# A change to a kernel

A Trainium2 kernel in raw Bass. Each change is traced through the code before it is run; then its result is given, and at the end why.

## The kernel

This version passes the check below. Parts that the changes do not touch are left out, as marked.

~~~python
from contextlib import ExitStack
import concourse.bass as bass
from concourse import mybir
F32 = mybir.dt.float32
BF16 = mybir.dt.bfloat16
I32 = mybir.dt.int32
ALU = mybir.AluOpType
ACT = mybir.ActivationFunctionType
AX = mybir.AxisListType
EPS = 1e-5
Q_PART = (0, 1, 2, 0, 1, 0)
K_PART = (0, 0, 0, 1, 1, 2)
SLOTS = len(Q_PART)
def perceiver_block(nc, x, ctx, mask, w_q, w_k, w_v, w_o, a_wqT, a_wkT, a_wvT, w_exp, b_exp, w_up,
                    up_bias, w_down, w_conT, bias_cols, bias_rows, out, q_scratch, q_full, row_scratch):
    B, S, D = x.shape
    KEYS = ctx.shape[1]
    H, DK = 16, 8
    KT = KEYS // 128
    PAIRS = H // 2
    G = B * PAIRS
    STEPS = KT // 2
    CHUNKS = KEYS // 512
    HID = w_exp.shape[1]
    HB = HID // 128
    STAGES = w_up.shape[0]
    ROWS = 16 * SLOTS
    MROWS = 3
    assert S == 128 and D == 128 and STEPS == 8 and CHUNKS == 4 and HB == 4
    with ExitStack() as es:
        def sb(name, shape, dt=F32):
            return es.enter_context(nc.sbuf_tensor(name, shape, dt))
        def psum(name, shape):
            return es.enter_context(nc.psum_tensor(name, shape, F32))
        def sem(name):
            return es.enter_context(nc.semaphore(name))
# ... lines 37 to 49 left out
        ident = sb("ident", [128, 128])
        identb = sb("identb", [128, 128], BF16)
        ones_rows = sb("ones_rows", [MROWS, KEYS // 2])
        cols = sb("cols", [128, 5])
        abq_s = sb("abq_s", [128, 1])
        rows = sb("rows", [128, 4, D])
        out_bias = sb("out_bias", [128, D])
        wq_sb, wk_sb, wv_sb, wo_sb = (sb(n, [128, D]) for n in ("wq_sb", "wk_sb", "wv_sb", "wo_sb"))
        aq_sb, ak_sb, av_sb = (sb(n, [128, D]) for n in ("aq_sb", "ak_sb", "av_sb"))
        ctx_sb = sb("ctx_sb", [128, KT, D])
        ctxT = sb("ctxT", [128, KEYS])
        kparts = sb("kparts", [128, 3, KEYS], BF16)
        krest = sb("krest", [128, 2, 512])
        kstack = sb("kstack", [128, 2, PAIRS, KEYS], BF16)
        qstack = sb("qstack", [128, B, PAIRS, 2 * S], BF16)
        vt = sb("vt", [128, 2, KT, H, DK + 1])
# ... lines 66 to 97 left out
        BLOCK = 32
        BLOCKS, INNER = HID // BLOCK, BLOCK.bit_length() - 1
# ... lines 100 to 118 left out
        ps_b = psum("ps_b", [128, 3, 512])
# ... lines 120 to 122 left out
        in_ctx = [sem(f"in_ctx{c}") for c in range(CHUNKS)]
# ... lines 124 to 131 left out
        dve = sem("dve_chain")
        pool = sem("pool_chain")
        act = sem("act_chain")
        consts = sem("consts")
        var_ready, rstd_ready, xn_ready, xnT_ps, xnT_ready, q_ps, qpair_ready = map(
            sem, ("var_ready", "rstd_ready", "xn_ready", "xnT_ps", "xnT_ready", "q_ps", "qpair_ready"))
        ctxT_ps, ctxT_ready, k_ps, k1_ready, k2_ready, k3_ready, v_ps, v_ready = map(
            sem, ("ctxT_ps", "ctxT_ready", "k_ps", "k1_ready", "k2_ready", "k3_ready", "v_ps", "v_ready"))
        a_ps, a_max, b_ps, p_ready, pv_done = map(sem, ("a_ps", "a_max", "b_ps", "p_ready", "pv_done"))
        negmax_ready, mparts_ready, m_ps, m_ready = map(sem, ("negmax_ready", "mparts_ready", "m_ps", "m_ready"))
        oT_ready, o_ps, osum_ready, att_ready, o_clear = map(sem, ("oT_ready", "o_ps", "osum_ready", "att_ready", "o_clear"))
        tail_ps, tail_sb, t_var, t_rs, t_xn_ready, s_max_ready, row_sums = map(
            sem, ("tail_ps", "tail_sb", "t_var", "t_rs", "t_xn_ready", "s_max_ready", "row_sums"))
        up_ready, up_b_ready, down_ready, up_ps, up_bps, up_bcol_ready, gelu_ready, dn_tps, w_dn_ready, dn_ps, y_ready = map(
# ... lines 146 to 154 left out
        def chain_of(eng, s):
            n = [0]
            def link(ins, wait=True):
                n[0] += 1
                ins.then_inc(s, 1)
                if wait:
                    eng.wait_ge(s, n[0])
            return link
        LAG = 2
        AHEAD = 2
        PREP = [(what, c) for c in range(CHUNKS) for what in ("turn", "k")] + [("v", c) for c in range(CHUNKS)]
        PREP_AT = {0: ("turn", 0), 2: ("turn", 1), 4: ("v", 0), 6: ("v", 1), 8: ("turn", 2), 14: ("turn", 3),
                   48: ("v", 2), 50: ("v", 3), 22: ("k", 0), 26: ("k", 1), 30: ("k", 2), 34: ("k", 3)}
        EARLY = {2: ("turn", 0), 3: ("turn", 1), 4: ("turn", 2), 5: ("turn", 3), 8: ("v", 0), 9: ("v", 1)}
        PREP_FIRST = {0: ("v", 2), 4: ("v", 3), 22: ("k", 0), 26: ("k", 1), 30: ("k", 2), 34: ("k", 3)}
        TAIL = ["turn_att", "project", "turn_x1", "qkv", "scores", "turn_p", "self_out", "turn_x2"]
        TAIL_AT = dict(zip((10, 12, 20, 38, 41, 44, 46, 54), TAIL))
        FFN_AT = {50: ("ffn", 0, "bias", 0), 52: ("ffn", 0, "down", 0)}
        def misc_task(g, k):
            b, p = divmod(g, PAIRS)
            at = STEPS * p + k
            prep_at = PREP_AT if b else PREP_FIRST
            if b + 1 < B and at in prep_at:
                return ("prep", b + 1) + prep_at[at]
            if b > 0 and at in TAIL_AT:
                return "tail", b - 1, TAIL_AT[at], 0
            if b == B - 1:
                return FFN_AT.get(at)
            return None
        SEARCH_AT = (48, 53, 57, 60)
        def ahead(g, k):
            if g == 0:
                return [(AHEAD - 1) * STEPS + 2 * k, (AHEAD - 1) * STEPS + 2 * k + 1]
            return [STEPS * (g + AHEAD) + k] if g + AHEAD < G else []
        def at(g, k, step):
            return STEPS * (g % PAIRS) + k == step
        def read_of(task):
            kind, b, what, c = task
            if kind == "ffn":
                return (up_bcol_ready if what == "bias" else w_dn_ready), 1
            if kind == "prep":
                if what == "k" and b >= B:
                    return g_k_ready, CHUNKS * (b - B) + c + 1
                return {"turn": ctxT_ready, "k": k2_ready, "v": v_ready}[what], CHUNKS * b + c + 1
            return tail_sb, len(TAIL) * b + TAIL.index(what) + 1
        MISC = (ps_m[:], ps_b[:, 2, :])
        bank, before = {}, {}
        last = [(v_ready, CHUNKS), (v_ready, CHUNKS)]
        for t_ in ([("prep", 1) + early_ for early_ in EARLY.values()]
                   + [misc_task(g_, k_) for g_ in range(G) for k_ in range(STEPS)]):
# ... lines 205 to 207 left out
                last[bank[t_]] = read_of(t_)
        second_free = last[1]
        for t_ in ([("tail", B - 1, what_, 0) for what_ in TAIL]
                   + [t_ for b_ in range(B, 2 * B) for t_ in [("prep", b_) + prep_ for prep_ in PREP]
                      + [("tail", b_, what_, 0) for what_ in TAIL]]):
            bank[t_] = 0
            before[t_] = last[0] if t_[:3] != ("prep", B, PREP[0][0]) or t_[3] != PREP[0][1] else (y_ready, B)
            last[0] = read_of(t_)
        PHASES = ((0, 1), (1, B))
        WARM, KEEP = 16, 8
        K_BANK = (ps_a[:, 0, :], ps_a[:, 1, :], ps_o[:, 1, :], ps_b[:, 1, :])
        V_BANK = (ps_m[:], ps_b[:, 0, :], ps_b[:, 2, :], ps_m[:])
        def k_loaded(b, p):
            if p < PAIRS - 2:
                return k_in[p], 16 * SLOTS * (b + 1)
            return (k_in[p], 16 * SLOTS * b) if b else (k_in_pool[p - PAIRS + 2], 16 * SLOTS)
        FFN_PHASES = ((0, B - 1), (B - 1, B))
        DOWN_BANK = (ps_o[:, 0, :], ps_o[:, 1, :], ps_a[:, 1, :], ps_m[:])
        def up_bank(j):
            return ps_b[:, j, :] if j < 3 else ps_a[:, 0, :]
        def g_bank(c):
            return ps_a[:, c, :] if c < 2 else ps_b[:, c - 2, :]
        def masked(eng):
            eng.wait_ge(flag_ready, 1)
            return eng.If(eng.value_load(flag[:], min_val=0, max_val=1) == 1)
        block = es.enter_context(nc.Block())
        @block.sync
        def _(sp):
            sp.dma_start(x_sb[:, 0, :], x[0]).then_inc(in_x, 16)
            sp.dma_start(ctx_sb[:, 0:4, :], ctx[0, 0:512, :].rearrange("(t k) d -> k t d", k=128)).then_inc(in_ctx[0], 16)
            sp.dma_start(wq_sb[:], w_q).then_inc(in_wq, 16)
            sp.dma_start(x_sb[:, 1:B, :], x[1:B].rearrange("b s d -> s b d")).then_inc(in_x1, 16)
            sp.dma_start(wk_sb[:], w_k).then_inc(in_wk, 16)
            sp.dma_start(cols[:], bias_cols).then_inc(in_wk, 16)
            for c in range(1, CHUNKS):
                sp.dma_start(ctx_sb[:, 4 * c:4 * c + 4, :],
                             ctx[0, 512 * c:512 * c + 512, :].rearrange("(t k) d -> k t d", k=128)).then_inc(in_ctx[c], 16)
            sp.dma_start(wv_sb[:], w_v).then_inc(in_wv, 16)
            sp.wait_ge(consts, 3)
            for buf in range(2):
                sp.dma_start(kstack[ROWS:ROWS + MROWS, buf, :, :].bitcast(F32),
                             ones_rows[:].unsqueeze(1).broadcast_to([MROWS, PAIRS, KEYS // 2])).then_inc(ones_in, 16)
            def load_q(b):
                for s in range(SLOTS):
                    sp.dma_start(qstack[16 * s:16 * s + 16, b, :, :],
                                 q_scratch[:, Q_PART[s], b, :].rearrange("(p r) c -> r p c", r=16)).then_inc(q_in[b], 16)
            def load_k(b, p, slots=range(SLOTS)):
                for s in slots:
                    sp.dma_start(kstack[16 * s:16 * s + 16, b % 2, p, :],
                                 kparts[16 * p:16 * p + 16, K_PART[s], :]).then_inc(k_in[p], 16)
            def load_ctx(b, c):
                sp.wait_ge(ctxT_ps, CHUNKS * (b - 1) + c + 1)
                sp.dma_start(ctx_sb[:, 4 * c:4 * c + 4, :],
                             ctx[b % B, 512 * c:512 * c + 512, :].rearrange("(t k) d -> k t d", k=128)).then_inc(in_ctx[c], 16)
            sp.wait_ge(qpair_ready, 2)
            sp.dma_start(q_scratch[:, :, 0, :], qpair[:, :, 0, :, :].rearrange("p i h s -> p i (h s)")).then_inc(q_out0, 16)
            sp.wait_ge(q_out0, 16)
            load_q(0)
            sp.wait_ge(k1_ready, CHUNKS)
            load_k(0, 0, range(0, 3))
            sp.wait_ge(k2_ready, CHUNKS)
            load_k(0, 0, range(3, 5))
            sp.wait_ge(k3_ready, CHUNKS)
            load_k(0, 0, range(5, 6))
            for c in range(CHUNKS):
# ... lines 273 to 282 left out
            for b in range(1, B):
                load_q(b)
            for dst, src in ((wo_sb, w_o), (aq_sb, a_wqT), (ak_sb, a_wkT), (av_sb, a_wvT)):
                sp.dma_start(dst[:], src).then_inc(in_tail, 16)
            for b in range(1, B):
                if b + 1 < B:
                    for c in range(CHUNKS):
                        load_ctx(b + 1, c)
                sp.wait_ge(k3_ready, CHUNKS * (b + 1))
                for p in range(PAIRS):
                    if b >= 2:
                        sp.wait_ge(b_ps, STEPS * ((b - 2) * PAIRS + p + 1))
                    load_k(b, p)
            for b in range(B):
                sp.wait_ge(b_ps, STEPS * (PAIRS * (B - 1) + b))
                sp.dma_start(mask_sb[:, b, :], mask[b, 0]).then_inc(mask_in, 16)
            def store(turn):
                for b in range(B):
                    sp.wait_ge(y_ready, B * turn + b + 1)
                    sp.dma_start(out[b], y_sb[:, b, :]).then_inc(y_out, 16)
                sp.wait_ge(y_out, 16 * B * (turn + 1))
            store(0)
            with masked(sp):
                sp.dma_start(g_q, q_full).then_inc(g_in_q, 16)
                for b in range(B):
                    for c in range(CHUNKS):
                        load_ctx(B + b, c)
                    if b >= 1:
                        sp.wait_ge(g_mask_read, b)
                    sp.dma_start(g_mask.bitcast(I32), mask[b, 0]).then_inc(g_in_mask, 16)
                store(1)
        @block.gpsimd
        def _(gp):
            link = chain_of(gp, pool)
            link(nc.gpsimd.memset(ident[:], 0.0))
            link(nc.gpsimd.affine_select(out=ident[:], in_=ident[:], compare_op=ALU.not_equal, fill=1.0, base=0,
                                         pattern=[[-1, 128]], channel_multiplier=1))
            nc.gpsimd.tensor_copy(identb[:], ident[:]).then_inc(consts, 1)
            nc.gpsimd.memset(neg_half[:], -0.5).then_inc(consts, 1)
            nc.gpsimd.memset(ones_rows[:], 1.0019378662109375).then_inc(consts, 1)
# ... lines 323 to 328 left out
            def split_third(b, c):
                n = CHUNKS * b + c
                gp.wait_ge(k2_ready, n + 1)
                sl = slice(512 * c, 512 * c + 512)
                nc.gpsimd.tensor_tensor(kparts[:, 2, sl], krest[:, c % 2, :], kparts[:, 1, sl],
                                        ALU.subtract).then_inc(k3_ready, 1)
            def split_max(g):
                i = g % 2
                gp.wait_ge(negmax_ready, g + 1)
                if g >= 2:
                    gp.wait_ge(m_ps, g - 1)
                link(nc.gpsimd.tensor_copy(mparts[:, i, :, 0], negmax[:, i, :]))
                link(nc.gpsimd.tensor_tensor(mrest[:, i, :], negmax[:, i, :], mparts[:, i, :, 0], ALU.subtract))
                link(nc.gpsimd.tensor_copy(mparts[:, i, :, 1], mrest[:, i, :]))
                nc.gpsimd.tensor_tensor(mparts[:, i, :, 2], mrest[:, i, :], mparts[:, i, :, 1],
                                        ALU.subtract).then_inc(mparts_ready, 1)
            def load_stage(n):
                src = w_up[n] if n < STAGES else w_down[2 * STAGES - 1 - n]
                gp.dma_start(stage_w[:, n % 2, :], src.partition_broadcast(128)).then_inc(in_stage[n % 2], 16)
# ... lines 348 to 387 left out
            PARTS = [("blocks", 0)] + [("up", n) for n in range(INNER)]
# ... lines 389 to 391 left out
            def power(i):
                gp.wait_ge(t_var, i + 1)
                nc.gpsimd.tensor_tensor(t_rstd[:], t_mom[:, 1:2], neg_half[:, 0:1], ALU.pow).then_inc(t_rs, 1)
            def load_k(p):
                for s in range(SLOTS):
                    gp.dma_start(kstack[16 * s:16 * s + 16, 0, p, :],
                                 kparts[16 * p:16 * p + 16, K_PART[s], :]).then_inc(k_in_pool[p - PAIRS + 2], 16)
# ... lines 399 to 405 left out
            for g in range(G):
# ... lines 407 to 409 left out
                if g == 0:
                    gp.dma_start(up_y[:, 0, :], w_exp).then_inc(in_ffn, 16)
                    gp.dma_start(down_y[:, STAGES % 2, :], w_conT).then_inc(in_ffn, 16)
                    gp.dma_start(block_y[:, 0, :], b_exp.rearrange("o (p c) -> (o p) c", p=BLOCKS)).then_inc(in_ffn, 16)
                    gp.dma_start(block_w[:], w_up[0:INNER, :].rearrange("s (p c) -> p s c", p=BLOCKS)).then_inc(in_ffn, 16)
                    gp.dma_start(ub_row[:], up_bias).then_inc(in_ffn, 16)
                    load_stage(0)
# ... lines 417 to 434 left out
        def _(act_e):
            link = chain_of(act_e, act)
            def take(task, src):
                kind, b, what, c = task
                n = CHUNKS * b + c
                sl = slice(512 * c, 512 * c + 512)
                if what == "turn":
                    act_e.wait_ge(ctxT_ps, n + 1)
                    nc.scalar.copy(ctxT[:, sl], src).then_inc(ctxT_ready, 1)
                elif what == "k" and b >= B:
                    act_e.wait_ge(k_ps, n + 1)
                    nc.scalar.activation(g_kT[:, sl], src, ACT.Identity, bias=cols[:, 1:2]).then_inc(g_k_ready, 1)
                elif what == "v" and b >= B:
                    act_e.wait_ge(v_ps, n + 1)
                    nc.scalar.copy(g_v[:, sl], src).then_inc(v_ready, 1)
                elif kind == "ffn":
                    return
                elif what == "k":
                    act_e.wait_ge(k_ps, n + 1)
                    if b == 0:
                        act_e.wait_ge(in_wk, 32)
                    elif c == 0:
                        for p in range(PAIRS):
                            act_e.wait_ge(*k_loaded(b - 1, p))
                    nc.scalar.activation(kparts[:, 0, sl], src, ACT.Identity, bias=cols[:, 1:2]).then_inc(k1_ready, 1)
                elif what == "v":
                    act_e.wait_ge(v_ps, n + 1)
                    if b >= 2:
                        act_e.wait_ge(pv_done, STEPS * PAIRS * (b - 1))
                    nc.scalar.copy(vt[:, b % 2, 4 * c:4 * c + 4, :, 0:DK],
                                   src.rearrange("p (t h d) -> p t h d", t=4, h=H)).then_inc(v_ready, 1)
                else:
                    if what in ("project", "self_out"):
                        return
                    act_e.wait_ge(tail_ps, len(TAIL) * b + TAIL.index(what) + 1)
                    if what == "turn_att":
                        nc.scalar.activation(attT[:], src[:, 0:S], ACT.Identity, bias=cols[:, 2:3]).then_inc(tail_sb, 1)
                    elif what == "turn_x1":
                        nc.scalar.copy(t_xnT[:], src[:, 0:S]).then_inc(tail_sb, 1)
                    elif what == "qkv":
                        link(nc.scalar.activation(s_qT[:], src[:, 0:S], ACT.Identity, bias=abq_s[:], scale=float(D) ** -0.5), wait=False)
                        link(nc.scalar.activation(s_kT[:], src[:, S:2 * S], ACT.Identity, bias=cols[:, 4:5]), wait=False)
                        nc.scalar.copy(s_v[:], src[:, 2 * S:2 * S + D]).then_inc(tail_sb, 1)
                    elif what == "scores":
                        act_e.wait_ge(s_max_ready, b + 1)
                        nc.scalar.activation(s_p[:], src[:, 0:S], ACT.Exp, bias=s_negmax[:],
                                             accum_out=s_sum[:]).then_inc(tail_sb, 1)
                    elif what == "turn_p":
                        nc.scalar.copy(s_pT[:], src[:, 0:S]).then_inc(tail_sb, 1)
                    elif what == "turn_x2":
                        nc.scalar.copy(f_xnT[:, S * (b % B):S * (b % B) + S], src[:, 0:S]).then_inc(tail_sb, 1)
            def exp_step(u):
                act_e.wait_ge(b_ps, u + 1)
                if u >= 4:
                    act_e.wait_ge(pv_done, u - 3)
                nc.scalar.activation(probs[:, u % 4, :], ps_b[:, u % 2, :], ACT.Exp).then_inc(p_ready, 1)
            def take_outputs(g):
                act_e.wait_ge(pv_done, STEPS * (g + 1))
                if g >= 2:
                    act_e.wait_ge(o_ps, g - 1)
                nc.scalar.copy(oT[:, g % 2, :], ps_o[:, g % 2, 0:S]).then_inc(oT_ready, 1)
            def place_max(g):
                act_e.wait_ge(m_ps, g + 1)
                nc.scalar.copy(qstack[ROWS:ROWS + MROWS, g // PAIRS, g % PAIRS, :],
                               ps_o[ROWS:ROWS + MROWS, g % 2, 256:384].bitcast(BF16)).then_inc(m_ready, 1)
            def take_xn(i):
                b0, b1 = PHASES[i]
                act_e.wait_ge(xnT_ps, i + 1)
                nc.scalar.copy(xnT[:, S * b0:S * b1], ps_m[:, S * b0:S * b1]).then_inc(xnT_ready, 1)
            take(("prep", 0, "turn", 0), ps_b[:, 0, :])
            take_xn(0)
            for c in range(CHUNKS):
                if c + 1 < CHUNKS:
                    take(("prep", 0, "turn", c + 1), ps_b[:, (c + 1) % 3, :])
                take(("prep", 0, "k", c), K_BANK[c])
                if c == 2:
                    take_xn(1)
            link(nc.scalar.mul(abq_s[:], cols[:, 3:4], float(D) ** -0.5))
            for c in range(CHUNKS):
                take(("prep", 0, "v", c), V_BANK[c])
# ... lines 515 to 528 left out
            def tail(b):
                for what in TAIL:
                    take(("tail", b, what, 0), ps_m[:])
            def hidden(turn, i):
                b0, b1 = FFN_PHASES[i]
                sl = slice(S * b0, S * b1)
                act_e.wait_ge(up_bcol_ready, 1)
                for j in range(HB):
                    act_e.wait_ge(up_ps, HB * (2 * turn + i) + j + 1)
                    nc.scalar.activation(f_h[:, j, sl], up_bank(j)[:, sl], ACT.Gelu,
                                         bias=up_bcol[:, j:j + 1]).then_inc(gelu_ready, 1)
            def last_tail(turn):
                for what in TAIL:
                    if what == "self_out":
                        hidden(turn, 0)
                    take(("tail", B * turn + B - 1, what, 0), ps_m[:])
                hidden(turn, 1)
# ... lines 546 to 563 left out
        def _(ve):
            link = chain_of(ve, dve)
            def norm_stats(src, st, mom, done):
                link(nc.vector.bn_stats(st, src))
                link(nc.vector.bn_aggr(mom, st))
                nc.vector.tensor_scalar_add(mom[:, 1:2], mom[:, 1:2], EPS).then_inc(done, 1)
            def split_k(b, c, src):
                n = CHUNKS * b + c
                sl = slice(512 * c, 512 * c + 512)
                ve.wait_ge(k1_ready, n + 1)
                if n >= 2:
                    ve.wait_ge(k3_ready, n - 1)
                link(nc.vector.scalar_tensor_tensor(out=krest[:, c % 2, :], in0=src, scalar=cols[:, 1:2],
                                                    in1=kparts[:, 0, sl], op0=ALU.add, op1=ALU.subtract))
                nc.vector.tensor_copy(kparts[:, 1, sl], krest[:, c % 2, :]).then_inc(k2_ready, 1)
            def chunk_max(ua):
                g, k = divmod(ua, STEPS)
                ve.wait_ge(a_ps, ua + 1)
                nc.vector.tensor_reduce(smax[:, g % 2, k // CHUNKS, k % CHUNKS:k % CHUNKS + 1], ps_a[:, ua % 2, :],
                                        AX.X, ALU.max).then_inc(a_max, 1)
            def row_max(g):
                ve.wait_ge(a_max, STEPS * (g + 1))
                if g >= 2:
                    ve.wait_ge(mparts_ready, g - 1)
                nc.vector.tensor_reduce(negmax[:, g % 2, :], smax[:, g % 2, :, :], AX.X, ALU.max,
                                        negate=True).then_inc(negmax_ready, 1)
            def sum_outputs(g):
                ve.wait_ge(o_ps, g + 1)
                src = ps_o[:, g % 2, 128:256].rearrange("q (e h r) -> q h r e", e=2, h=2)[:, :, 0:DK + 1, :]
                nc.vector.tensor_reduce(osum[:, (g // PAIRS) % 2, g % PAIRS, :, :], src, AX.X, ALU.add).then_inc(osum_ready, 1)
            def normalise(b):
                if b < B:
                    ve.wait_ge(osum_ready, PAIRS * (b + 1))
                if b >= 1:
                    ve.wait_ge(tail_ps, len(TAIL) * (b - 1) + 1)
                i = b % 2
                link(nc.vector.reciprocal(rsum[:, i, :, :], osum[:, i, :, :, DK]))
                nc.vector.tensor_tensor(att[:].rearrange("q (p h d) -> q p h d", p=PAIRS, h=2), osum[:, i, :, :, 0:DK],
                                        rsum[:, i, :, :].unsqueeze(3).broadcast_to([128, PAIRS, 2, DK]),
                                        ALU.mult).then_inc(att_ready, 1)
            def take(task, src):
                kind, b, what, c = task
                if what == "k" and b < B:
                    split_k(b, c, src)
                    return
                if kind == "ffn":
                    if what == "bias":
                        ve.wait_ge(up_bps, 1)
                        nc.vector.tensor_copy(up_bcol[:], src[:, 0:HB]).then_inc(up_bcol_ready, 1)
                    else:
                        ve.wait_ge(dn_tps, 1)
                        nc.vector.tensor_copy(xnT[:], src).then_inc(w_dn_ready, 1)
                    return
                if kind == "prep" or what not in ("project", "scores", "self_out"):
                    return
                if what == "self_out":
                    ve.wait_ge(tail_sb, len(TAIL) * b + TAIL.index("scores") + 1)
                    link(nc.vector.reciprocal(s_rsum[:], s_sum[:]))
                ve.wait_ge(tail_ps, len(TAIL) * b + TAIL.index(what) + 1)
                if what == "project":
                    nc.vector.tensor_tensor(x1[:], src[:, 0:D], xo_sb[:, b % B, :], ALU.add).then_inc(tail_sb, 1)
                    ve.wait_ge(tail_sb, len(TAIL) * b + TAIL.index(what) + 1)
                    norm_stats(x1[:], t_stats[:], t_mom[:], t_var)
                    link(nc.vector.tensor_tensor(x1v[:], x1[:], rows[:, 1, :], ALU.add), wait=False)
                elif what == "scores":
                    nc.vector.tensor_reduce(s_negmax[:], src[:, 0:S], AX.X, ALU.max, negate=True).then_inc(s_max_ready, 1)
                elif what == "self_out":
                    nc.vector.scalar_tensor_tensor(out=x2[:, b % B, :], in0=src[:, 0:D], scalar=s_rsum[:], in1=x1v[:],
                                                   op0=ALU.mult, op1=ALU.add).then_inc(tail_sb, 1)
                    ve.wait_ge(tail_sb, len(TAIL) * b + TAIL.index(what) + 1)
                    norm_stats(x2[:, b % B, :], t_stats[:], t_mom[:], t_var)
            def tail_norm(b, second):
                ve.wait_ge(t_rs, 2 * b + second + 1)
                nc.vector.tensor_scalar(t_xn[:], x2[:, b % B, :] if second else x1[:], t_mom[:, 0:1], t_rstd[:],
                                        ALU.subtract, ALU.mult).then_inc(t_xn_ready, 1)
            def search_mask(b):
                ve.wait_ge(mask_in, 16 * B)
                nc.vector.tensor_reduce(mask_min[:, b:b + 1], mask_sb[:, b, :], AX.X, ALU.min,
                                        apply_absolute_value=True).then_inc(mask_read, 1)
            def lowest_mask():
                ve.wait_ge(mask_read, B)
                nc.vector.tensor_reduce(mask_low[:], mask_min[:], AX.X, ALU.min).then_inc(low_ready, 1)
            def set_flag():
                ve.wait_ge(low_ps, 1)
                nc.vector.tensor_reduce(flag_f[:], ps_o[0:1, 0, 0:128], AX.X, ALU.min).then_inc(low_read, 1)
                ve.wait_ge(low_read, 1)
                nc.vector.tensor_scalar(flag[:], flag_f[:], 0.0, None, ALU.is_equal).then_inc(flag_ready, 1)
            def split_q(i):
                b0, b1 = PHASES[i]
                sl = slice(S * b0, S * b1)
                ve.wait_ge(q_ps, i + 1)
                link(nc.vector.tensor_scalar(qf[:, sl], ps_o[:, 0, sl], cols[:, 0:1], float(DK) ** -0.5, ALU.add, ALU.mult))
                link(nc.vector.tensor_copy(qparts[:, 0, sl], qf[:, sl]))
                link(nc.vector.tensor_tensor(qrest[:, sl], qf[:, sl], qparts[:, 0, sl], ALU.subtract))
                link(nc.vector.tensor_copy(qparts[:, 1, sl], qrest[:, sl]))
                link(nc.vector.tensor_tensor(qparts[:, 2, sl], qrest[:, sl], qparts[:, 1, sl], ALU.subtract))
                for j in range(2):
                    nc.vector.tensor_scalar(qpair[:, :, b0:b1, j, :], qparts[:, :, sl].rearrange("p i (b s) -> p i b s", s=S),
                                            parity[:, j:j + 1], None, ALU.mult).then_inc(qpair_ready, 1)
            def norm_x(i):
                b0, b1 = PHASES[i]
                ve.wait_ge(rstd_ready, i + 1)
                for b in range(b0, b1):
                    nc.vector.tensor_scalar(xn[:, b, :], x_sb[:, b, :], moments[:, b, 0:1], rstd[:, b:b + 1],
                                            ALU.subtract, ALU.mult).then_inc(xn_ready, 1)
            def stats_x(i):
                b0, b1 = PHASES[i]
                ve.wait_ge((in_x, in_x1)[i], 16)
                for b in range(b0, b1):
                    link(nc.vector.bn_stats(stats[:, b, :], x_sb[:, b, :]), wait=(b == b1 - 1))
                for b in range(b0, b1):
                    link(nc.vector.bn_aggr(moments[:, b, :], stats[:, b, :]), wait=(b == b1 - 1))
                nc.vector.tensor_scalar_add(moments[:, b0:b1, 1], moments[:, b0:b1, 1], EPS).then_inc(var_ready, 1)
# ... lines 677 to 720 left out
            def tail(b):
                for what in TAIL:
                    if what in ("turn_x1", "turn_x2"):
                        tail_norm(b, what == "turn_x2")
                    take(("tail", b, what, 0), ps_m[:])
                    if (b, what) == (B - 1, "project"):
                        lowest_mask()
                    if (b, what) == (B - 1, "qkv"):
                        set_flag()
            def result(turn):
                if turn == 0:
                    ve.wait_ge(down_ready, 1)
                link(nc.vector.tensor_tensor(x2b[:], x2[:], out_bias[:].unsqueeze(1).broadcast_to([128, B, D]), ALU.add))
                for b in range(B):
                    ve.wait_ge(dn_ps, B * turn + b + 1)
                    nc.vector.tensor_tensor(y_sb[:, b, :], DOWN_BANK[b][:, 0:D], x2b[:, b, :], ALU.add).then_inc(y_ready, 1)
            tail(B - 1)
            result(0)
            with masked(ve):
# ... lines 740 to 742 left out
                for b in range(B):
# ... lines 744 to 747 left out
                    LINKS = 2 * CHUNKS
# ... lines 749 to 770 left out
        def _(pe):
            def put(task, dst):
                kind, b, what, c = task
                n = CHUNKS * b + c
                if what == "bias":
                    pe.wait_ge(up_b_ready, 1)
                    for j in range(HB):
                        ins = nc.tensor.matmul(dst[:, j:j + 1], up_b[:, 128 * j:128 * j + 128], ident[0:1, 0:1],
                                               start=True, stop=True)
                    ins.then_inc(up_bps, 1)
                elif what == "down":
                    pe.wait_ge(down_ready, 1)
                    for j in range(HB):
                        ins = nc.tensor.transpose(dst[:, 128 * j:128 * j + 128], down_y[:, 0, 128 * j:128 * j + 128], ident[:])
                    ins.then_inc(dn_tps, 1)
                elif what == "turn":
                    pe.wait_ge(in_ctx[c], 16 * (b + 1))
                    for t in range(4):
                        ins = nc.tensor.transpose(dst[:, 128 * t:128 * t + 128], ctx_sb[:, 4 * c + t, :], ident[:])
                    ins.then_inc(ctxT_ps, 1)
                elif what == "k":
                    pe.wait_ge(ctxT_ready, n + 1)
                    pe.wait_ge(in_wk, 32)
                    nc.tensor.matmul(dst, wk_sb[:], ctxT[:, 512 * c:512 * c + 512], start=True, stop=True).then_inc(k_ps, 1)
                elif what == "v":
                    pe.wait_ge(ctxT_ready, n + 1)
                    pe.wait_ge(in_wv, 16)
                    for t in range(4):
                        key = 512 * c + 128 * t
                        ins = nc.tensor.matmul(dst[:, 128 * t:128 * t + 128], ctxT[:, key:key + 128], wv_sb[:],
                                               start=True, stop=True)
                    ins.then_inc(v_ps, 1)
                elif what == "turn_att":
                    pe.wait_ge(att_ready, b + 1)
                    nc.tensor.transpose(dst[:, 0:S], att[:], ident[:]).then_inc(tail_ps, 1)
                elif what == "project":
                    pe.wait_ge(in_tail, 64)
                    nc.tensor.matmul(dst[:, 0:D], attT[:], wo_sb[:], start=True, stop=True).then_inc(tail_ps, 1)
                elif what in ("turn_x1", "turn_x2"):
                    pe.wait_ge(t_xn_ready, 2 * b + 1 + (what == "turn_x2"))
                    nc.tensor.transpose(dst[:, 0:S], t_xn[:], ident[:]).then_inc(tail_ps, 1)
                elif what == "qkv":
                    nc.tensor.matmul(dst[:, 0:S], aq_sb[:], t_xnT[:], start=True, stop=True)
                    nc.tensor.matmul(dst[:, S:2 * S], ak_sb[:], t_xnT[:], start=True, stop=True)
                    nc.tensor.matmul(dst[:, 2 * S:2 * S + D], t_xnT[:], av_sb[:], start=True, stop=True).then_inc(tail_ps, 1)
                elif what == "scores":
                    nc.tensor.matmul(dst[:, 0:S], s_qT[:], s_kT[:], start=True, stop=True).then_inc(tail_ps, 1)
                elif what == "turn_p":
                    nc.tensor.transpose(dst[:, 0:S], s_p[:], ident[:]).then_inc(tail_ps, 1)
                elif what == "self_out":
                    nc.tensor.matmul(dst[:, 0:D], s_pT[:], s_v[:], start=True, stop=True).then_inc(tail_ps, 1)
            def put_misc(task):
                pe.wait_ge(*before[task])
                if task[0] == "tail" and task[2] != TAIL[0]:
                    pe.wait_ge(tail_sb, len(TAIL) * task[1] + TAIL.index(task[2]))
                put(task, MISC[bank[task]])
            def scores_by_query(ua):
                g, k = divmod(ua, STEPS)
                b, p = divmod(g, PAIRS)
                if k == 0:
                    pe.wait_ge(*k_loaded(b, p))
                    pe.wait_ge(q_in[b], 16 * SLOTS)
                if ua >= 2:
                    pe.wait_ge(a_max, ua - 1)
                h, c = divmod(k, CHUNKS)
                nc.tensor.matmul(ps_a[:, ua % 2, :], qstack[0:ROWS, b, p, S * h:S * h + S],
                                 kstack[0:ROWS, b % 2, p, 512 * c:512 * c + 512], start=True, stop=True).then_inc(a_ps, 1)
# ... lines 838 to 871 left out
            def turn_outputs(g):
                pe.wait_ge(oT_ready, g + 1)
                if g + 2 < G:
                    pe.wait_ge(m_ready, g + 3)
                nc.tensor.transpose(ps_o[:, g % 2, 128:256], oT[:, g % 2, :], ident[:]).then_inc(o_ps, 1)
            def turn_max(g):
                pe.wait_ge(mparts_ready, g + 1)
                if g >= 2:
                    pe.wait_ge(oT_ready, g - 1)
                for h in range(2):
                    ins = nc.tensor.transpose(ps_o[ROWS:ROWS + MROWS, g % 2, 256 + 64 * h:320 + 64 * h].bitcast(BF16),
                                              mparts[:, g % 2, h, :], identb[:])
                ins.then_inc(m_ps, 1)
            def turn_xn(i):
                for b in range(*PHASES[i]):
                    pe.wait_ge(xn_ready, b + 1)
                    ins = nc.tensor.transpose(ps_m[:, S * b:S * b + S], xn[:, b, :], ident[:])
                ins.then_inc(xnT_ps, 1)
            def project_q(i):
                sl = slice(S * PHASES[i][0], S * PHASES[i][1])
                pe.wait_ge(xnT_ready, i + 1)
                nc.tensor.matmul(ps_o[:, 0, sl], wq_sb[:], xnT[:, sl], start=True, stop=True).then_inc(q_ps, 1)
            def keep_clock(n, dst=ps_b[:, 0, 0:64]):
                for i in range(n):
                    nc.tensor.transpose(dst.bitcast(BF16), identb[:], identb[:])
            pe.wait_ge(consts, 1)
            keep_clock(WARM)
            put(("prep", 0, "turn", 0), ps_b[:, 0, :])
            turn_xn(0)
            keep_clock(KEEP, ps_a[:, 1, 0:64])
            pe.wait_ge(in_wq, 16)
            project_q(0)
            put(("prep", 0, "k", 0), K_BANK[0])
            put(("prep", 0, "turn", 1), ps_b[:, 1, :])
            put(("prep", 0, "turn", 2), ps_b[:, 2, :])
            put(("prep", 0, "k", 1), K_BANK[1])
            pe.wait_ge(ctxT_ready, 1)
            put(("prep", 0, "turn", 3), ps_b[:, 0, :])
            put(("prep", 0, "k", 2), K_BANK[2])
            turn_xn(1)
            put(("prep", 0, "k", 3), K_BANK[3])
            project_q(1)
            for c in range(CHUNKS):
                if c == 1:
                    pe.wait_ge(ctxT_ready, CHUNKS)
                if c == 3:
                    pe.wait_ge(v_ready, 1)
                put(("prep", 0, "v", c), V_BANK[c])
            pe.wait_ge(k2_ready, CHUNKS)
            pe.wait_ge(v_ready, CHUNKS)
            keep_clock(2 * WARM)
            for ua in range((AHEAD - 1) * STEPS):
# ... lines 924 to 952 left out
            def tail(b):
                for what in TAIL:
                    put_misc(("tail", b, what, 0))
            def up(turn, i, j):
                b0, b1 = FFN_PHASES[i]
                pe.wait_ge(tail_sb, len(TAIL) * (B * turn + b1))
                if (turn, i) == (0, 0):
                    pe.wait_ge(*((p_ready, STEPS * G), (p_ready, STEPS * G), second_free, (a_max, STEPS * G))[j])
                nc.tensor.matmul(up_bank(j)[:, S * b0:S * b1], up_y[:, STAGES % 2, 128 * j:128 * j + 128],
                                 f_xnT[:, S * b0:S * b1], start=True, stop=True).then_inc(up_ps, 1)
            def down(turn, b):
                i = int(b == B - 1)
                pe.wait_ge(w_dn_ready, 1)
                pe.wait_ge(gelu_ready, HB * (2 * turn + i + 1))
                if (turn, b) == (0, 0):
                    pe.wait_ge(low_read, 1)
                for j in range(HB):
                    ins = nc.tensor.matmul(DOWN_BANK[b][:, 0:D], f_h[:, j, S * b:S * b + S], w_dn[:, j, :],
                                           start=(j == 0), stop=(j == HB - 1))
                ins.then_inc(dn_ps, 1)
# ... lines 973 to 988 left out
            with masked(pe):
                for b in range(B):
# ... lines 991 to 994 left out
                    with pe.Fori(0, H) as h:
                        n = h + H * b + 1
                        pe.wait_ge(g_qh_ready, n)
                        for c in range(CHUNKS):
                            ins = nc.tensor.matmul(g_bank(c), g_qh, g_kT[:, 512 * c:512 * c + 512], start=True, stop=True)
                        ins.then_inc(g_s_ps, 1)
                        pe.wait_ge(g_p_ready, n)
                        for t in range(KT):
                            ins = nc.tensor.transpose(g_bank(t // 4)[:, 128 * (t % 4):128 * (t % 4) + 128],
                                                      g_s[:, 128 * t:128 * t + 128], ident[:])
                        ins.then_inc(g_pT_ps, 1)
                        pe.wait_ge(g_pT_ready, n)
                        for t in range(KT):
                            ins = nc.tensor.matmul(ps_m[:, 0:DK], g_pT[:, 128 * t:128 * t + 128],
                                                   g_v[:, bass.ds(h * DK + D * t, DK)], start=(t == 0), stop=(t == KT - 1))
                        ins.then_inc(g_o_ps, 1)
                    pe.wait_ge(g_o_read, 2 * H * (b + 1))
                    if b < B - 1:
                        tail(B + b)
                last_tail(1)
def kernel(**inputs):
    import numpy as np
    import concourse.bacc as bacc
    from concourse.bass_utils import run_bass_kernel_spmd
    def arr(name):
        return np.asarray(inputs[name])
    def flat(a):
        return a.reshape(1, -1)
    arrays = {
        "x": arr("x"),
        "ctx": arr("ctx_1024"),
        "mask": arr("mask_Bx1xSxS2_if1"),
        "w_q": arr("L0_xattn_Wq"), "w_k": arr("L0_xattn_Wk"), "w_v": arr("L0_xattn_Wv"), "w_o": arr("L0_xattn_Wo"),
        "a_wqT": arr("L0_attn_wq").T, "a_wkT": arr("L0_attn_wk").T, "a_wvT": arr("L0_attn_wv").T,
        "w_exp": arr("L0_ffn_W_exp"), "b_exp": flat(arr("L0_ffn_b_exp")),
        "w_up": arr("L0_ffn_up_weights").reshape(len(arr("L0_ffn_up_weights")), -1),
        "up_bias": flat(arr("L0_ffn_up_bias")),
# ... lines 1032 to 1038 left out
    aps = [nc.dram_tensor(f"in_{n}", a.shape, mybir.dt.from_np(a.dtype), kind="ExternalInput").ap() for n, a in arrays.items()]
    shape = arrays["x"].shape
    out = nc.dram_tensor("out_x", shape, F32, kind="ExternalOutput").ap()
    q_scratch = nc.dram_tensor("q_scratch", (128, 3, shape[0], 2 * shape[1]), BF16).ap()
    q_full = nc.dram_tensor("q_full", (128, shape[0] * shape[1]), F32).ap()
    row_scratch = nc.dram_tensor("row_scratch", arrays["b_exp"].shape, F32).ap()
# ... lines 1045 to 1048 left out
~~~

## The check

Each version is built for the chip and then run in the instruction-level simulator with its race detector on. The run must end, and the outputs must be finite and agree with the reference within bounds. A version can fail by a data race, a semaphore race, a deadlock, NaN or inf, wrong values, a read of memory that it has not written, or a refusal by the build. The simulator fills memory that was never written with NaN and refuses most reads of bytes that still belong to an earlier tile.

## Change 1, to the kernel above

~~~diff
--- before.py
+++ after.py
@@ -11,10 +11,10 @@
 Q_PART = (0, 1, 2, 0, 1, 0)
 K_PART = (0, 0, 0, 1, 1, 2)
 SLOTS = len(Q_PART)
-def perceiver_block(nc, x, ctx, mask, w_q, w_k, w_v, w_o, a_wqT, a_wkT, a_wvT, w_exp, b_exp, w_up,
+def perceiver_block(nc, x, ctxT_in, mask, w_q, w_k, w_v, w_o, a_wqT, a_wkT, a_wvT, w_exp, b_exp, w_up,
                     up_bias, w_down, w_conT, bias_cols, bias_rows, out, q_scratch, q_full, row_scratch):
     B, S, D = x.shape
-    KEYS = ctx.shape[1]
+    KEYS = ctxT_in.shape[2]
     H, DK = 16, 8
     KT = KEYS // 128
     PAIRS = H // 2
@@ -56,7 +56,6 @@
         out_bias = sb("out_bias", [128, D])
         wq_sb, wk_sb, wv_sb, wo_sb = (sb(n, [128, D]) for n in ("wq_sb", "wk_sb", "wv_sb", "wo_sb"))
         aq_sb, ak_sb, av_sb = (sb(n, [128, D]) for n in ("aq_sb", "ak_sb", "av_sb"))
-        ctx_sb = sb("ctx_sb", [128, KT, D])
         ctxT = sb("ctxT", [128, KEYS])
         kparts = sb("kparts", [128, 3, KEYS], BF16)
         krest = sb("krest", [128, 2, 512])
@@ -135,8 +134,8 @@
         consts = sem("consts")
         var_ready, rstd_ready, xn_ready, xnT_ps, xnT_ready, q_ps, qpair_ready = map(
             sem, ("var_ready", "rstd_ready", "xn_ready", "xnT_ps", "xnT_ready", "q_ps", "qpair_ready"))
-        ctxT_ps, ctxT_ready, k_ps, k1_ready, k2_ready, k3_ready, v_ps, v_ready = map(
-            sem, ("ctxT_ps", "ctxT_ready", "k_ps", "k1_ready", "k2_ready", "k3_ready", "v_ps", "v_ready"))
+        k_ps, k1_ready, k2_ready, k3_ready, v_ps, v_ready = map(
+            sem, ("k_ps", "k1_ready", "k2_ready", "k3_ready", "v_ps", "v_ready"))
         a_ps, a_max, b_ps, p_ready, pv_done = map(sem, ("a_ps", "a_max", "b_ps", "p_ready", "pv_done"))
         negmax_ready, mparts_ready, m_ps, m_ready = map(sem, ("negmax_ready", "mparts_ready", "m_ps", "m_ready"))
         oT_ready, o_ps, osum_ready, att_ready, o_clear = map(sem, ("oT_ready", "o_ps", "osum_ready", "att_ready", "o_clear"))
@@ -162,10 +161,10 @@
             return link
         LAG = 2
         AHEAD = 2
-        PREP = [(what, c) for c in range(CHUNKS) for what in ("turn", "k")] + [("v", c) for c in range(CHUNKS)]
-        PREP_AT = {0: ("turn", 0), 2: ("turn", 1), 4: ("v", 0), 6: ("v", 1), 8: ("turn", 2), 14: ("turn", 3),
+        PREP = [("k", c) for c in range(CHUNKS)] + [("v", c) for c in range(CHUNKS)]
+        PREP_AT = {4: ("v", 0), 6: ("v", 1),
                    48: ("v", 2), 50: ("v", 3), 22: ("k", 0), 26: ("k", 1), 30: ("k", 2), 34: ("k", 3)}
-        EARLY = {2: ("turn", 0), 3: ("turn", 1), 4: ("turn", 2), 5: ("turn", 3), 8: ("v", 0), 9: ("v", 1)}
+        EARLY = {8: ("v", 0), 9: ("v", 1)}
         PREP_FIRST = {0: ("v", 2), 4: ("v", 3), 22: ("k", 0), 26: ("k", 1), 30: ("k", 2), 34: ("k", 3)}
         TAIL = ["turn_att", "project", "turn_x1", "qkv", "scores", "turn_p", "self_out", "turn_x2"]
         TAIL_AT = dict(zip((10, 12, 20, 38, 41, 44, 46, 54), TAIL))
@@ -195,7 +194,7 @@
             if kind == "prep":
                 if what == "k" and b >= B:
                     return g_k_ready, CHUNKS * (b - B) + c + 1
-                return {"turn": ctxT_ready, "k": k2_ready, "v": v_ready}[what], CHUNKS * b + c + 1
+                return {"k": k2_ready, "v": v_ready}[what], CHUNKS * b + c + 1
             return tail_sb, len(TAIL) * b + TAIL.index(what) + 1
         MISC = (ps_m[:], ps_b[:, 2, :])
         bank, before = {}, {}
@@ -211,7 +210,7 @@
                    + [t_ for b_ in range(B, 2 * B) for t_ in [("prep", b_) + prep_ for prep_ in PREP]
                       + [("tail", b_, what_, 0) for what_ in TAIL]]):
             bank[t_] = 0
-            before[t_] = last[0] if t_[:3] != ("prep", B, PREP[0][0]) or t_[3] != PREP[0][1] else (y_ready, B)
+            before[t_] = last[0] if t_ != ("prep", B) + PREP[0] else (y_ready, B)
             last[0] = read_of(t_)
         PHASES = ((0, 1), (1, B))
         WARM, KEEP = 16, 8
@@ -234,14 +233,13 @@
         @block.sync
         def _(sp):
             sp.dma_start(x_sb[:, 0, :], x[0]).then_inc(in_x, 16)
-            sp.dma_start(ctx_sb[:, 0:4, :], ctx[0, 0:512, :].rearrange("(t k) d -> k t d", k=128)).then_inc(in_ctx[0], 16)
+            sp.dma_start(ctxT[:, 0:512], ctxT_in[0, :, 0:512]).then_inc(in_ctx[0], 16)
             sp.dma_start(wq_sb[:], w_q).then_inc(in_wq, 16)
             sp.dma_start(x_sb[:, 1:B, :], x[1:B].rearrange("b s d -> s b d")).then_inc(in_x1, 16)
             sp.dma_start(wk_sb[:], w_k).then_inc(in_wk, 16)
             sp.dma_start(cols[:], bias_cols).then_inc(in_wk, 16)
             for c in range(1, CHUNKS):
-                sp.dma_start(ctx_sb[:, 4 * c:4 * c + 4, :],
-                             ctx[0, 512 * c:512 * c + 512, :].rearrange("(t k) d -> k t d", k=128)).then_inc(in_ctx[c], 16)
+                sp.dma_start(ctxT[:, 512 * c:512 * c + 512], ctxT_in[0, :, 512 * c:512 * c + 512]).then_inc(in_ctx[c], 16)
             sp.dma_start(wv_sb[:], w_v).then_inc(in_wv, 16)
             sp.wait_ge(consts, 3)
             for buf in range(2):
@@ -256,9 +254,9 @@
                     sp.dma_start(kstack[16 * s:16 * s + 16, b % 2, p, :],
                                  kparts[16 * p:16 * p + 16, K_PART[s], :]).then_inc(k_in[p], 16)
             def load_ctx(b, c):
-                sp.wait_ge(ctxT_ps, CHUNKS * (b - 1) + c + 1)
-                sp.dma_start(ctx_sb[:, 4 * c:4 * c + 4, :],
-                             ctx[b % B, 512 * c:512 * c + 512, :].rearrange("(t k) d -> k t d", k=128)).then_inc(in_ctx[c], 16)
+                sp.wait_ge(k_ps, CHUNKS * (b - 1) + c + 1)
+                sp.wait_ge(v_ps, CHUNKS * (b - 1) + c + 1)
+                sp.dma_start(ctxT[:, 512 * c:512 * c + 512], ctxT_in[b % B, :, 512 * c:512 * c + 512]).then_inc(in_ctx[c], 16)
             sp.wait_ge(qpair_ready, 2)
             sp.dma_start(q_scratch[:, :, 0, :], qpair[:, :, 0, :, :].rearrange("p i h s -> p i (h s)")).then_inc(q_out0, 16)
             sp.wait_ge(q_out0, 16)
@@ -286,13 +284,16 @@
                 sp.dma_start(dst[:], src).then_inc(in_tail, 16)
             for b in range(1, B):
                 if b + 1 < B:
-                    for c in range(CHUNKS):
+                    for c in range(2):
                         load_ctx(b + 1, c)
                 sp.wait_ge(k3_ready, CHUNKS * (b + 1))
                 for p in range(PAIRS):
                     if b >= 2:
                         sp.wait_ge(b_ps, STEPS * ((b - 2) * PAIRS + p + 1))
                     load_k(b, p)
+                if b + 1 < B:
+                    for c in range(2, CHUNKS):
+                        load_ctx(b + 1, c)
             for b in range(B):
                 sp.wait_ge(b_ps, STEPS * (PAIRS * (B - 1) + b))
                 sp.dma_start(mask_sb[:, b, :], mask[b, 0]).then_inc(mask_in, 16)
@@ -438,10 +439,7 @@
                 kind, b, what, c = task
                 n = CHUNKS * b + c
                 sl = slice(512 * c, 512 * c + 512)
-                if what == "turn":
-                    act_e.wait_ge(ctxT_ps, n + 1)
-                    nc.scalar.copy(ctxT[:, sl], src).then_inc(ctxT_ready, 1)
-                elif what == "k" and b >= B:
+                if what == "k" and b >= B:
                     act_e.wait_ge(k_ps, n + 1)
                     nc.scalar.activation(g_kT[:, sl], src, ACT.Identity, bias=cols[:, 1:2]).then_inc(g_k_ready, 1)
                 elif what == "v" and b >= B:
@@ -501,11 +499,8 @@
                 b0, b1 = PHASES[i]
                 act_e.wait_ge(xnT_ps, i + 1)
                 nc.scalar.copy(xnT[:, S * b0:S * b1], ps_m[:, S * b0:S * b1]).then_inc(xnT_ready, 1)
-            take(("prep", 0, "turn", 0), ps_b[:, 0, :])
             take_xn(0)
             for c in range(CHUNKS):
-                if c + 1 < CHUNKS:
-                    take(("prep", 0, "turn", c + 1), ps_b[:, (c + 1) % 3, :])
                 take(("prep", 0, "k", c), K_BANK[c])
                 if c == 2:
                     take_xn(1)
@@ -783,17 +778,12 @@
                     for j in range(HB):
                         ins = nc.tensor.transpose(dst[:, 128 * j:128 * j + 128], down_y[:, 0, 128 * j:128 * j + 128], ident[:])
                     ins.then_inc(dn_tps, 1)
-                elif what == "turn":
+                elif what == "k":
                     pe.wait_ge(in_ctx[c], 16 * (b + 1))
-                    for t in range(4):
-                        ins = nc.tensor.transpose(dst[:, 128 * t:128 * t + 128], ctx_sb[:, 4 * c + t, :], ident[:])
-                    ins.then_inc(ctxT_ps, 1)
-                elif what == "k":
-                    pe.wait_ge(ctxT_ready, n + 1)
                     pe.wait_ge(in_wk, 32)
                     nc.tensor.matmul(dst, wk_sb[:], ctxT[:, 512 * c:512 * c + 512], start=True, stop=True).then_inc(k_ps, 1)
                 elif what == "v":
-                    pe.wait_ge(ctxT_ready, n + 1)
+                    pe.wait_ge(in_ctx[c], 16 * (b + 1))
                     pe.wait_ge(in_wv, 16)
                     for t in range(4):
                         key = 512 * c + 128 * t
@@ -896,24 +886,17 @@
                     nc.tensor.transpose(dst.bitcast(BF16), identb[:], identb[:])
             pe.wait_ge(consts, 1)
             keep_clock(WARM)
-            put(("prep", 0, "turn", 0), ps_b[:, 0, :])
             turn_xn(0)
             keep_clock(KEEP, ps_a[:, 1, 0:64])
             pe.wait_ge(in_wq, 16)
             project_q(0)
             put(("prep", 0, "k", 0), K_BANK[0])
-            put(("prep", 0, "turn", 1), ps_b[:, 1, :])
-            put(("prep", 0, "turn", 2), ps_b[:, 2, :])
             put(("prep", 0, "k", 1), K_BANK[1])
-            pe.wait_ge(ctxT_ready, 1)
-            put(("prep", 0, "turn", 3), ps_b[:, 0, :])
             put(("prep", 0, "k", 2), K_BANK[2])
             turn_xn(1)
             put(("prep", 0, "k", 3), K_BANK[3])
             project_q(1)
             for c in range(CHUNKS):
-                if c == 1:
-                    pe.wait_ge(ctxT_ready, CHUNKS)
                 if c == 3:
                     pe.wait_ge(v_ready, 1)
                 put(("prep", 0, "v", c), V_BANK[c])
@@ -1022,7 +1005,7 @@
         return a.reshape(1, -1)
     arrays = {
         "x": arr("x"),
-        "ctx": arr("ctx_1024"),
+        "ctxT": arr("ctx_1024").transpose(0, 2, 1),
         "mask": arr("mask_Bx1xSxS2_if1"),
         "w_q": arr("L0_xattn_Wq"), "w_k": arr("L0_xattn_Wk"), "w_v": arr("L0_xattn_Wv"), "w_o": arr("L0_xattn_Wo"),
         "a_wqT": arr("L0_attn_wq").T, "a_wkT": arr("L0_attn_wk").T, "a_wvT": arr("L0_attn_wv").T,
~~~

### Trace

1. The hunks in order.
 - Signature: `ctx` becomes `ctxT_in`, and `KEYS` is its dim 2.
 - The tile `ctx_sb` goes, as do the semaphores `ctxT_ps` and `ctxT_ready`.
 - `PREP`, `PREP_AT` and `EARLY` lose "turn". `read_of` and the special `before` entry follow.
 - SP: the first loads write `ctxT` directly. `load_ctx` waits on `k_ps` and `v_ps`, and is split into chunks 0-1 before `load_k` and chunks 2-3 after it.
 - ACT: the turn branch and its start-up calls go.
 - PE: the turn branch goes; k and v wait on `in_ctx[c]`. The start-up turns and two `ctxT_ready` waits go.
 - Host: `ctx_1024` is transposed to (0, 2, 1).

2. Shape and layout. The old path transposed [key, d] tiles into `ctxT[d, key]`. The host now gives [B, 128, KEYS], and `CHUNKS == 4` makes KEYS 2048. `ctxT_in[0, :, 0:512]` is 128 rows of 512 fp32, 2 KiB each, matching `ctxT[:, 0:512]` in shape and dtype. Both matmuls read the same `ctxT` slices as before, so values are unchanged. The array keeps its third place in the dict. Part of `kernel` is left out; the neighbouring entries already use `.T` views. SBUF use falls by KT*D*4 = 8 KiB per partition.

3. First reads of `ctxT`. k chunk c waits `in_ctx[c], 16 * (b + 1)` and v waits the same. For b=0 the value is 16, the full count of the one load issued so far. The next load on that semaphore is `load_ctx(1, c)`, held by `k_ps >= c+1` and `v_ps >= c+1`, thus after both PE waits. No wait can be met by a later load's partial increments, which is the danger that the Trainium skill's DMA page describes for two transfers in flight on one semaphore.

4. Can a reload overwrite a chunk still being read? `load_ctx(b, c)` needs `CHUNKS * (b - 1) + c + 1` on both counters, so each must be counted in chunk order. k runs at 22, 26, 30, 34. v of batch 1 runs as EARLY 0, 1, then PREP_FIRST at 0 and 4 for 2, 3; later batches run it at 4, 6, 48, 50. Both are monotone. For `load_ctx(3, 2)` the waits are `k_ps >= 11` and `v_ps >= 11`, exactly batch 2's chunk 2. The v increment sits only on the last of four matmuls; the TensorEngine page states that matmuls start and complete in program order, so the first three are covered.

5. Start-up PSUM banks, with turns removed.
 - k0 goes to `ps_a` 0, k1 to `ps_a` 1, k2 to `ps_o` 1, k3 to `ps_b` 1. Only PE warm-up writes preceded any of these, in the printed stream.
 - v0 goes to `ps_m`, where ACT's `take_xn(1)` reads. `project_q(1)` waits `xnT_ready` 2 before v0, so that read has ended.
 - v1 goes to `ps_b` 0 and v2 to `ps_b` 2. Their former readers were the turn copies, which no longer exist, so the removed `ctxT_ready, CHUNKS` wait guarded nothing left.
 - v3 goes to `ps_m` behind `v_ready, 1`.
 - The later `keep_clock(2 * WARM)` into `ps_b` 0 follows `v_ready, CHUNKS`.

6. Did a removed wait also order `project_q(1)` behind `split_q(0)`, which reads `ps_o` bank 0? The removed waits were on `ctxT_ready`, incremented by ACT. At that stage ACT's printed program waits only on PE counts and `in_wk`, never on the vector engine. They could not have carried that order. What does link it, `xn_ready` from `norm_x(1)`, is unchanged; the vector engine's start order is left out. `turn_xn(1)` against `take_xn(0)` in `ps_m` is ordered by `project_q(0)` waiting `xnT_ready` 1.

7. ACT start-up. `take_xn(0)` waits `xnT_ps` 1. Then k0 waits `k_ps` 1 and `in_wk` 32 before using `cols`. PE's k0 follows `project_q(0)`, which needs `xnT_ready` 1. There is no cycle. The vector engine's `split_k` reads the same k bank only after `k1_ready`, so ACT and it do not meet in a bank.

8. The MISC banks. Lines 205 to 207, which assign `bank`, are left out. `before` and `last` are rebuilt from the new task list, and every remaining prep and tail task has a `read_of`: k gives `k2_ready` (after both readers), v gives `v_ready`, tail gives `tail_sb`. `second_free = last[1]` moves with it. The special entry `("prep", B) + PREP[0]` is now `("prep", B, "k", 0)`, equal to the first turn-two key, so it still waits `(y_ready, B)`.

9. SP order, for deadlock. MISC's four DOWN_BANK entries and the 512-wide `S` slices imply B = 4.
 - Batch 1 loads: their call lies in left-out lines 273-282. The new waits need at most `k_ps` 4 and `v_ps` 4, which PE reaches in start-up without any `load_k`. EARLY's v0 and v1 come after that, and previously the early turns needed the same loads sooner.
 - b=1: `load_ctx(2, 0..1)` needs k_ps 5, 6 and v_ps 5, 6: the k steps 22 and 26 of phase 0. Then `k3_ready >= 8`, later in that phase; `load_k(1, p)` without a `b_ps` wait; then `load_ctx(2, 2..3)` on v_ps 7, 8, reached at steps 0 and 4.
 - b=2: k_ps 9, 10 at phase 1 steps 22, 26; `k3_ready >= 12` needs k2 and k3 of batch 2, whose `in_ctx` 48 for chunks 2, 3 was issued in the b=1 trip. `load_k(2, 7)` needs `b_ps >= 64`. Then `load_ctx(3, 2..3)` needs v_ps 11, 12, at phase 1 steps 48, 50.
 - b=3: `k3_ready >= 16` needs phase 2, whose chunks are all loaded by then.

10. Would the unsplit order have hung, and does the split fully avoid it? With all four chunks ahead of `load_k(2)`, SP would sit until step 50, with `load_k(2)` late but not circular. In the split order ACT's k0 of batch 3 waits `k_loaded(2, p)`, issued before phase 2 step 22. ACT's k0 of batch 2 waits `k_loaded(1, p)`, issued after phase 0's splits. Neither depends on a later PE step.

11. Masked turn. `load_ctx(B, c)` needs 16 + c - 3 at most 16 on both counters, final after turn one. `load_ctx(B+1, c)` needs v of batch B, which needs only loads already issued; batch B's mask load precedes it on SP. The views behind `g_pT`, `g_s` and others are left out, so an alias with `ctxT` cannot be excluded or asserted.

12. Weighing. Ordering, counts, banks and layout all close on printed lines. The riskiest new access is the DMA into `ctxT` under PE's reads; `sp.wait_ge(k_ps, ...)` with `sp.wait_ge(v_ps, ...)` closes it. What remains is left-out text, chiefly the start order and the masked views. The forecast is a pass.

Verdict before the run: it passes the check (chance of passing: 88 in 100).

### Result

The version passed the check. It also gave the right result on a Trainium2 chip.

## Why change 1 passed

A near version deadlocked:

~~~text
DeadlockException: Deadlock detected!
simulate(): machine quiescent with 6 timeline(s) still parked — deadlock:
  Core 0: PE waits for SP, SP waits for PE.
  The program has branches, so an instruction said to be still to come may never run.
  Core 0: PE is stuck at I-5265 (EventSemaphore, just before kernel.py:823): k_in0 (Sem122) is 192 and must be >= 288. SP I-227 (DMACopy, kernel.py:254) would add 16, but comes 4 instructions after I-221, where SP is stuck; 11 more instructions would add to it.
[cut]
~~~

From that version to this one:

~~~diff
--- before.py
+++ after.py
@@ -285,5 +285,5 @@
             for b in range(1, B):
                 if b + 1 < B:
-                    for c in range(CHUNKS):
+                    for c in range(2):
                         load_ctx(b + 1, c)
                 sp.wait_ge(k3_ready, CHUNKS * (b + 1))
@@ -292,4 +292,7 @@
                         sp.wait_ge(b_ps, STEPS * ((b - 2) * PAIRS + p + 1))
                     load_k(b, p)
+                if b + 1 < B:
+                    for c in range(2, CHUNKS):
+                        load_ctx(b + 1, c)
             for b in range(B):
                 sp.wait_ge(b_ps, STEPS * (PAIRS * (B - 1) + b))
~~~

The place most at risk is the SP order around `load_k(2, p)`. `ahead` returns `STEPS * (g + AHEAD) + k`, so batch 2 pair 0 (g = 16) is scored from g = 14, which is step 48 of phase 1. There `scores_by_query` waits on `k_loaded(2, 0)`: 16 * 6 * 3 = 288.

The near version issued all four `load_ctx(3, c)` before `load_k(2, 0)`. Chunks 2 and 3 wait for `v_ps` 11 and 12, and `PREP_AT` places those matmuls at steps 48 and 50. Chunk 3's matmul is behind the step-48 wait in any case. SP therefore waited for PE and PE for SP. The message shows this: `k_in0` is 192, meaning two batches loaded, and 288 is needed. SP's parked wait is not named; it is likely one of the `v_ps` waits for chunks 2 or 3.

The passing version calls `load_ctx(b + 1, c)` for `range(2, CHUNKS)` after the `load_k` loop. The gates left in front of `load_k(2, p)` are `k_ps` 10, `v_ps` 10, `k3_ready` 12 and `b_ps` up to 64, all due before step 48. The rule comes from the code and the message: SP runs its waits in order.

The trace in hindsight. The forecast was right, but step 10 dismissed the very cycle that the split removes. It calls the unsplit order "late but not circular"; it is circular, because the consumer of `load_k(2, 0)` sits at step 48, before `v_ps` 12 at step 50. Step 9 decided the case: its values 11, 12 and 64 recount correctly, yet it never placed that consumer, which `ahead` gives.

Step 8 says "k gives `k2_ready`"; for `b >= B`, `read_of` returns `g_k_ready`. Two smaller slips changed nothing: step 2 puts the array third in the dict, but it is second, after "x"; and step 9 speaks of "MISC's four DOWN_BANK entries", but `MISC` has two entries and `DOWN_BANK` is a separate tuple.

Step 6's vector-engine start order, step 8's bank assignment and step 11's masked views rested on left-out lines. The pass shows no fault there on the path run; whether the masked branch was taken is not printed.

To carry over. When a reload on an in-order queue gains a wait on a later consumer, find the step at which the loads queued behind it are first needed, counting any run-ahead such as `AHEAD`, and check that the awaited increment comes before that step.
